# A change to a kernel

A Trainium2 kernel in raw Bass. Each change is traced through the code before it is run; then its result is given, and at the end why.

## The inputs

From the reference program:

~~~python
kernel_name = 'mk_adj_preln_d2_adj_r2_7ee320'
~~~

The reference program's inputs, by name, type and shape:

~~~text
x: float32 [8192, 128]
adj: float32 [8192, 8192]
L0_gnn_W: float32 [128, 128]
L0_gnn_b: float32 [128]
L1_gnn_gcn_w: float32 [128, 128]
L1_gnn_gcn_b: float32 [128]
L1_gnn_ln_g: float32 [128]
L1_gnn_ln_b: float32 [128]
L1_gnn_w_in: float32 [128, 512]
L1_gnn_conv_w: float32 [256, 4]
L1_gnn_conv_b: float32 [256]
L1_gnn_w_xp: float32 [256, 40]
L1_gnn_w_dt: float32 [8, 256]
L1_gnn_b_dt: float32 [256]
L1_gnn_A_log: float32 [256, 16]
L1_gnn_D_skip: float32 [256]
L1_gnn_w_out: float32 [256, 128]
~~~

## The kernel

This version passes the check below. Parts that the changes do not touch are left out, as marked.

~~~python
# ... lines 1 to 3 stand in the diff
P = 128
N = 8192
F = 128
DI = 256
DS = 16
RANK = 8
HALVES = DI // P
STRIP = 1024
NS = N // STRIP
TPS = STRIP // P
BJ = 256
JT = BJ // P
NB = N // BJ
BPS = STRIP // BJ
# ... lines 18 to 23 stand in the diff
ARENA = 25 * STRIP + T + 8
CPS = STRIP // T
CT = T // P
NBC = 2 * DS
RANKS = NBC
LOW = 2 * NBC
KP = LOW + NBC
KD = KP + RANK
CONV = 4
LN_EPS = 1e-5
DEG_EPS = 1e-9
HSB = 10
# ... lines 36 to 44 stand in the diff
S1B = 3
CSB = 3
SPARED = 3
F32 = mybir.dt.float32
# ... lines 49 to 55 left out
def chunk_at(g, stage):
    k, n = divmod(g - stage, DS)
    return k if n == 0 and 0 <= k < NCH else None
def build(nc, adj, x, w0t, b0, gcn_w, gcn_b, ln_g, ln_b, w_in, conv_rows, conv_b, w_x, w_dt, b_dt, a_log, d_skip,
# ... lines 60 to 70 left out
    loads += [("C", k, p) for k in (0, 1) for p in pairs_of[k]]
    loads += [("C", k, p) for k in (2, 3) for p in pairs_of[k][BPS // 2:]]
    loads += [("C", k, p) for k in range(4, NCH) for p in pairs_of[k]]
# ... lines 74 to 80 stand in the diff
        slot_of.append(slot)
    adds_at, blocks_at = {}, {}
# ... lines 83 to 91 left out
    adds_per_strip = NB - 1
# ... lines 93 to 95 left out
    for q, (phase, i, _) in enumerate(loads):
# ... lines 97 to 102 left out
    FIRST_SLOT, LAST_SLOT = GCN, DS * (NCH - 1) + STORE + 1
    slots = list(range(FIRST_SLOT - 1, LAST_SLOT))
    products = {g: [] for g in slots}
    units = {k: [(k, p, j) for p in pairs_of[k] for j in range(PJ)] for k in range(NCH)}
    ahead = BPS // 2 * PJ
# ... lines 108 to 127 stand in the diff
    for g in range(FIRST_SLOT, LAST_SLOT):
        for stage, kinds in ((GCN, ["gcn"]), (OUT, ["out"]), (TRANSPOSE, ["tr"]), (XZ, ["xz0"]), (XZ + 1, ["xz1"]),
                             (XZ + 2, ["xz2"]), (XZ + 3, ["xz3"]), (DBC, ["dbc"]), (DT, ["dt0"]),
# ... lines 131 to 134 left out
    misc_at = {key: m for m, key in enumerate(misc)}
    with ExitStack() as ctx:
        def sb(name, shape, dt=F32):
            return ctx.enter_context(nc.sbuf_tensor(name, shape, dt))
        def sem(name):
            return ctx.enter_context(nc.semaphore(name))
        ring = sb("ring", [P, RING, BLOCK])
# ... lines 142 to 147 left out
        adj_parts = nc.alloc_sbuf_tensor_at("adj_parts", [P, 2, 2, STRIP], F32R, offset=arena_offset + 4 * N)
# ... lines 149 to 151 left out
        def work(cols):
            top[0] += cols
            assert top[0] <= ARENA
            return arena[:, top[0] - cols:top[0]]
# ... lines 156 to 158 left out
        rowacc = [work(BLOCK) for _ in range(2)]
        top[0] = after_xs
        s0 = work(STRIP)
# ... lines 162 to 167 stand in the diff
            for d in dims:
                size *= d
            v = work(size)
# ... lines 171 to 173 left out
        s1 = [work2(T) for _ in range(S1B)]
        gbuf = work2(CT, F)
# ... lines 176 to 179 left out
        bcv = work2(T)
# ... lines 181 to 188 left out
        yg = work2(HALVES, T)
        x1t = work2(CT, F)
        parts = [sb(f"parts{i}", [KD, T], F32R) for i in range(2)]
        ident = sb("ident", [P, P])
        pick = sb("pick", [KP, NBC], F32R)
        ones = sb("ones", [P, 1])
# ... lines 195 to 197 left out
        gb_sb = sb("gb_sb", [P, F])
# ... lines 199 to 201 left out
        cols_sb = sb("cols_sb", [P, 3, HALVES])
# ... lines 203 to 209 left out
        stats = sb("stats", [P, TPS, 6])
        mv = sb("mv", [P, TPS, 2])
        base = sb("base", [P, TPS])
        minus_half = sb("minus_half", [P, TPS])
        rstd = sb("rstd", [P, TPS])
        nmr = sb("nmr", [P, TPS])
        ps = ctx.enter_context(nc.psum_tensor("ps", [P, 8, MM], F32))
        acc0 = [ps[:, 0:2, :], ps[:, 2:4, :]]
        ps_deg = ps[:, 4, 0:TPS]
# ... lines 219 to 221 left out
        y_ps = ps[:, 0:2, :]
        misc_ps = ps[:, 7, :]
# ... lines 224 to 230 stand in the diff
        consts_done = sem("consts_done")
        wdt_low = sem("wdt_low")
        wdt_placed = sem("wdt_placed")
        wdt_ready = sem("wdt_ready")
# ... lines 235 to 245 stand in the diff
        part_ready = sem("part_ready")
        layer0_sum = sem("layer0_sum")
# ... lines 248 to 250 left out
        x1_out = [sem(f"x1_out{i}") for i in range(2)]
        l1_staged = sem("l1_staged")
        l1_out = sem("l1_out")
        l1_back = [sem(f"l1_back{i}") for i in range(S1B)]
# ... lines 255 to 260 left out
        pieces_done = sem("pieces_done")
        s1_ready = sem("s1_ready")
# ... lines 263 to 274 stand in the diff
        c_out = sem("c_out")
        c_in = [sem(f"c_in{i}") for i in range(CSB)]
# ... lines 277 to 284 left out
        nsum_done = sem("nsum_done")
        y_free = sem("y_free")
        yg_ready = sem("yg_ready")
        x1t_in = sem("x1t_in")
        out_done = sem("out_done")
        NORM_C = 2 * NS
# ... lines 291 to 293 left out
        def rows(v, n):
            return v.rearrange("p (t f) -> p t f", t=n)
        def halves(v):
# ... lines 297 to 302 stand in the diff
            eng.wait_ge(misc_free, misc_at[kind, k] + 1)
        QUADS = DS // 4
        QUAD_CHUNKS = NCH - SPARED
        def sums(k, n):
            if k < QUAD_CHUNKS:
                return QUADS * k + n // 4 + 1
            return QUADS * QUAD_CHUNKS + DS // 2 * (k - QUAD_CHUNKS) + n // 2 + 1
# ... lines 310 to 321 left out
        def _(sp):
            def load(q):
                _, i, s = loads[q]
                old = last_in_slot[q]
                if old is not None:
                    if old in adds_at:
                        sp.wait_ge(adds_done, adds_at[old])
                    if old in blocks_at:
                        sp.wait_ge(blocks_done, blocks_at[old])
                    if old in pieces_at:
                        sp.wait_ge(lo_ready, pieces_at[old])
                    sp.wait_ge(ring_in[slot_of[q]], 16 * (turn_of[q] - 1))
# ... lines 334 to 343 stand in the diff
                for b in range(BPS):
                    if i:
                        sp.wait_ge(adds_done, adds_per_strip * i)
                        sp.wait_ge(diag_done, i)
                        sp.wait_ge(diag_in[b], 16 * i)
                    sp.dma_start(diag[:, b, :], adj[BPS * i + b, i]).then_inc(diag_in[b], 16)
# ... lines 350 to 352 left out
            q = first_c
            for g in slots:
# ... lines 355 to 360 stand in the diff
                        sp.wait_ge(c_in[pair % CSB], 16 * (pair // CSB))
                    sp.dma_start(csb[pair % CSB], c_dram[k:k + 1, n * T:(n + 2) * T].rearrange("a (n t) -> a n t", n=2)
                                 .to_broadcast([P, 2, T])).then_inc(c_in[pair % CSB], 16)
# ... lines 364 to 368 left out
        def _(pool):
            nc.gpsimd.memset(wdt_sb[:, :], 0.0).then_inc(cleared, 1)
            nc.gpsimd.memset(wx_sb[:, :, RANKS:LOW], 0.0).then_inc(cleared, 1)
# ... lines 372 to 391 stand in the diff
                        pool.wait_ge(dbu_done, DS * (k - 1))
                    pool.wait_ge(dt_ready, k + 1)
                    pool.wait_ge(u_ready, k + 1)
# ... lines 395 to 401 stand in the diff
                    buf = hs[g % HSB]
                    pool.wait_ge(state_saved, g + 1)
                    pool.wait_ge(c_in[g // 2 % CSB], 16 * (g // (2 * CSB) + 1))
                    c_row = csb[g // 2 % CSB][:, g % 2:g % 2 + 1, :].to_broadcast([P, HALVES, T])
                    nc.gpsimd.tensor_tensor(buf, buf, c_row, ALU.mult).then_inc(mult_done, 1)
                    k, n = divmod(g, DS)
                    if k < QUAD_CHUNKS and n % 4 == 2 and n >= 6:
# ... lines 409 to 411 left out
                        nc.gpsimd.tensor_tensor(first, first, second, ALU.add).then_inc(quad_done, 1)
# ... lines 413 to 425 left out
        def _(dve):
            steps = [0]
            def step(ins):
                steps[0] += 1
                ins.then_inc(dve_step, 1)
                dve.wait_ge(dve_step, steps[0])
            powers = [0]
            def tile_stats(tiles, first=0):
                for t, v in enumerate(tiles, first):
                    ins = nc.vector.bn_stats(stats[:, t, :], v)
                return ins
# ... lines 437 to 451 stand in the diff
                for r, c in ((0, 0), (RANKS, 0), (LOW, LOW)):
                    nc.vector.tensor_copy(pick[r:r + NBC, :], ident[r:r + NBC, c:c + NBC])
                ranks = slice(RANKS, RANKS + RANK)
                step(nc.vector.tensor_copy(wdt_parts[ranks, :], wdt_sb[ranks, :]))
                nc.vector.tensor_tensor(l1_stage[ranks, 0:DI], wdt_sb[ranks, :], wdt_parts[ranks, :].bitcast(F32),
                                        ALU.subtract).then_inc(wdt_low, 1)
# ... lines 458 to 467 left out
            def scale_h0(i):
                dve.wait_ge(pow_done, powers[0])
                deg = dcol[:, i * TPS:(i + 1) * TPS]
                nc.vector.tensor_copy(deg, rstd[:, :]).then_inc(norm_ready, 1)
                dve.wait_ge(norm_ready, powers[0])
                hv = rows(h0[:, i * STRIP:(i + 1) * STRIP], TPS)
                nc.vector.tensor_tensor(hv, hv, deg.unsqueeze(2).to_broadcast([P, TPS, F]),
                                        ALU.mult).then_inc(h0_ready, 1)
            total_adds = 0
            for i in range(NS):
                order = [("ring", load_at["A", i, s]) for s in pass_a_order(i)] + [("diag", b) for b in range(BPS)]
                def arrived(where):
# ... lines 480 to 486 stand in the diff
                    dve.wait_ge(fold_done, i - 1)
                acc = rowacc[i % 2]
                first, second = arrived(order[0]), arrived(order[1])
                total_adds += 1
                nc.vector.tensor_tensor(acc, first, second, ALU.add).then_inc(adds_done, 1)
                for n, where in enumerate(order[2:]):
# ... lines 493 to 496 left out
                    if n == 4:
                        if i == 1:
                            constants()
                        if i == 2:
                            dve.wait_ge(wdt_placed, 16)
                            nc.vector.tensor_copy(wdt_parts[:, :], wdt_sb[0:KD, :]).then_inc(wdt_ready, 1)
                        dve.wait_ge(xs_in[i % 2], 16 * (i // 2 + 1))
# ... lines 504 to 515 stand in the diff
                buf, blk = r % 2, r // JT
                if a == 0:
                    s = loads[q][2]
                    dve.wait_ge(h_hi_ready, 2 * (blk + 1))
                    for layer, h in enumerate((h0, h1)):
                        nc.vector.tensor_tensor(h_parts[:, blk % 2, layer, 1, :],
                                                h[:, JT * s * F:JT * (s + 1) * F],
# ... lines 523 to 529 stand in the diff
                if stage == 0 and n:
                    dve.wait_ge(layer0_sum, n)
# ... lines 532 to 544 left out
                if stage == 3:
                    dve.wait_ge(xs_in[n % 2], 16 * (NS // 2 + n // 2 + 1))
                    if n >= 2:
                        dve.wait_ge(x1_out[n % 2], 16 * (n // 2))
                    if n:
                        dve.wait_ge(normed, NS + n)
# ... lines 551 to 553 left out
                tiles = [tile_of(x1[n % 2], t) for t in range(TPS)]
                if stage == 4:
# ... lines 556 to 564 stand in the diff
                strip_pieces = [(load_at["B", i, s], a) for s in reversed(range(BPS * (i + 1), NB)) for a in range(JT)]
                for m, (q, a) in enumerate(strip_pieces):
                    if r >= 2:
                        dve.wait_ge(pieces_done, r - 1)
# ... lines 569 to 575 stand in the diff
                    if handover[k] != g:
# ... lines 577 to 584 stand in the diff
                        nc.vector.tensor_copy(s1[k % S1B], sums_in).then_inc(s1_ready, 1)
                if 0 <= g < NCH * DS:
                    k, n = divmod(g, DS)
# ... lines 588 to 590 left out
                    if g:
                        dve.wait_ge(scan_done, 2 * g - 1)
# ... lines 593 to 598 stand in the diff
                    if g >= HSB:
                        k_old, n_old = divmod(g - HSB, DS)
                        if k_old < QUAD_CHUNKS and n_old % 4:
                            dve.wait_ge(quad_done, (g - HSB) // 4 + 1)
                        else:
                            dve.wait_ge(nsum_done, sums(k_old, n_old))
                    dve.wait_ge(dbu_done, g + 1)
# ... lines 606 to 653 stand in the diff
                        last = nc.tensor.matmul(acc[:, c, :], tile_of(h, JT * s + a),
                                                blk[:, (c * JT + a) * MM:(c * JT + a + 1) * MM],
                                                start=start and a == 0, stop=stop and a == JT - 1)
                return last
            pe.wait_ge(consts_done, 3)
            def diagonal(i):
                pe.wait_ge(h0_ready, i + 1)
                for b in range(BPS):
                    pe.wait_ge(diag_in[b], 16 * (i + 1))
# ... lines 663 to 676 stand in the diff
                if i >= 2:
                    pe.wait_ge(part_ready, i - 1)
# ... lines 679 to 726 left out
            for n, i in enumerate(reversed(range(NS - 2)), 1):
# ... lines 728 to 730 left out
                for m, (s, a) in enumerate(strip_pieces):
                    start, stop = m == 0, m == len(strip_pieces) - 1
                    pe.wait_ge(hi_ready, r + 1)
                    pe.wait_ge(h_lo_ready, 2 * (r // JT + 1))
                    last = split_product(acc0[i % 2], r, a, 0, start, stop)
                    if stop:
                        last.then_inc(layer0_sum, 1)
                    if start:
                        pe.wait_ge(l1_staged, n)
# ... lines 740 to 742 left out
                        through_w(n, i + 1)
            through_w(NS - 1, 0)
# ... lines 745 to 751 stand in the diff
                            pe.wait_ge(normed, NORM_C - k // 2)
                        else:
                            pe.wait_ge(s1_ready, k - 1)
                    last = nc.tensor.matmul(acc_c[k % 2] if k >= 2 else y_ps[:, k, :], tile_of(h1, PJ * p + j),
                                            blk[:, j * T:(j + 1) * T],
                                            start=first and j == 0, stop=last_p and j == PJ - 1)
                    if j == PJ - 1:
                        last.then_inc(blocks_done, 1)
            def use_misc(key):
                if misc_at[key]:
                    pe.wait_ge(misc_free, misc_at[key])
                return misc_ps
            c_products(products[FIRST_SLOT - 1])
# ... lines 765 to 771 stand in the diff
                    nc.tensor.matmul(b_ps[(g + 1) % 2], pick[:, nn:nn + 1].to_broadcast([KP, P]), pv[0:KP, :],
                                     start=True, stop=True).then_inc(b_ready, 1)
                for n in range(QUADS):
                    k = chunk_at(g, 4 * n + QSUM[n])
# ... lines 776 to 782 stand in the diff
                        last.then_inc(nsum_done, 1)
                G, odd = divmod(g - NSUM, 2)
                if not odd and QUAD_CHUNKS * DS // 2 <= G < NCH * DS // 2:
# ... lines 786 to 792 stand in the diff
                                                    start=pair == 0 and j == 0,
                                                    stop=pair == DS // 2 - 1 and j == 1)
                    last.then_inc(nsum_done, 1)
                k = chunk_at(g, GCN)
                if k is not None:
                    pe.wait_ge(s1_ready, k + 1)
                    m_ps = use_misc(("gcn", k))
                    for t in range(CT):
                        last = nc.tensor.matmul(m_ps[:, t * F:(t + 1) * F], s1[k % S1B][:, t * P:(t + 1) * P],
                                                gw_sb[:, :], start=True, stop=True)
                    last.then_inc(misc_full, 1)
                k = chunk_at(g, OUT)
                if k is not None:
                    pe.wait_ge(yg_ready, k + 1)
                    m_ps = use_misc(("out", k))
                    for t in range(CT):
                        for h in range(HALVES):
                            last = nc.tensor.matmul(m_ps[:, t * F:(t + 1) * F], yg[:, h, t * P:(t + 1) * P],
# ... lines 811 to 819 left out
                for c in range(2 * HALVES):
                    k = chunk_at(g, XZ + c)
                    if k is not None:
                        evacuated(pe, "tr", k)
                        m_ps = use_misc((f"xz{c}", k))
                        if c < HALVES:
                            pe.wait_ge(halo_done, k + 1)
                            pe.wait_ge(w_conv_ready, 1)
                            for tap in range(CONV):
                                last = nc.tensor.matmul(m_ps, w_conv[:, tap, c * P:(c + 1) * P],
                                                        h_t[:, 1 + tap:1 + tap + T],
                                                        start=tap == 0, stop=tap == CONV - 1)
                        else:
                            last = nc.tensor.matmul(m_ps, w_in_sb[:, c * P:(c + 1) * P], h_t[:, CONV:CONV + T],
                                                    start=True, stop=True)
                        last.then_inc(misc_full, 1)
                k = chunk_at(g, DBC)
                if k is not None:
                    pe.wait_ge(u_ready, k + 1)
                    m_ps = use_misc(("dbc", k))
                    for h in range(HALVES):
                        last = nc.tensor.matmul(m_ps[0:KD, :], wx_sb[:, h, :], u[k % 2][:, h, :],
                                                start=h == 0, stop=h == HALVES - 1)
                    last.then_inc(misc_full, 1)
                for h in range(HALVES):
# ... lines 845 to 851 stand in the diff
                c_products(products[g])
        @block.scalar
        def _(act):
# ... lines 855 to 861 left out
            def normalise(src, dst, n, func):
                for t in range(n):
                    last = nc.scalar.activation(dst[t], src[t], func, bias=nmr[:, t:t + 1], scale=rstd[:, t:t + 1])
                last.then_inc(normed, 1)
# ... lines 866 to 896 left out
            def high_part(r, q, a):
                buf, blk = r % 2, r // JT
                if r >= 2:
                    act.wait_ge(pieces_done, r - 1)
                if a == 0:
                    s = loads[q][2]
                    for layer, h in enumerate((h0, h1)):
                        if layer:
                            act.wait_ge(normed, NS + NS - s // BPS)
# ... lines 906 to 912 stand in the diff
                act.wait_ge(norm_ready, 2 * NS + n + 1)
# ... lines 914 to 917 left out
                act.dma_start(x1_dram[:, i * STRIP:(i + 1) * STRIP], x1[n % 2]).then_inc(x1_out[n % 2], 16)
# ... lines 919 to 926 left out
            def move_layer1(n, i):
# ... lines 928 to 936 left out
                act.dma_start(upper1_dram[:, i * STRIP:(i + 1) * STRIP], l1_stage).then_inc(l1_out, 16)
            layer1_input(0)
            r = 0
            for n, i in enumerate(reversed(range(NS - 2)), 1):
                strip_pieces = [(load_at["B", i, s], a) for s in reversed(range(BPS * (i + 1), NB)) for a in range(JT)]
                for m, (q, a) in enumerate(strip_pieces):
# ... lines 943 to 946 left out
                    if m == 7:
# ... lines 948 to 956 stand in the diff
                act.wait_ge(misc_full, misc_at[key] + 1)
                src = misc_of(*key)[0:dst.shape[0], :]
                nc.scalar.activation(dst, src, ACT.Identity if more else ACT.Copy, **more)\
                    .then_inc(misc_free, 1)
            for g in range(FIRST_SLOT, LAST_SLOT):
# ... lines 962 to 966 left out
                if 0 <= g + 2 < NCH * DS:
# ... lines 968 to 970 left out
                    for h in range(HALVES):
# ... lines 972 to 979 stand in the diff
                k = chunk_at(g, LOAD_X1)
                if k is not None:
                    act.wait_ge(out_done, 16 * k)
                    act.dma_start(x1t, rows(x1_dram[:, k * T:(k + 1) * T], CT)).then_inc(x1t_in, 16)
                k = chunk_at(g, BIAS)
# ... lines 985 to 995 stand in the diff
                        evacuated(act, "tr", k - 1)
                        nc.scalar.activation(h_t[:, 1:CONV], h_t[:, T + 1:T + CONV], ACT.Copy).then_inc(halo_done, 1)
# ... lines 998 to 1013 left out
                if k is not None:
                    evacuated(act, "xz1", k)
                    nc.scalar.activation(u[k % 2], cv, ACT.Silu).then_inc(u_ready, 1)
                    evacuated(act, "xz3", k)
# ... lines 1018 to 1029 stand in the diff
                    k = chunk_at(g, DT + h)
                    if k is not None:
                        if k >= 2 and h == 0:
                            act.wait_ge(w_ready, k - 1)
                        evacuate((f"dt{h}", k), dt[k % 2][:, h, :], bias=cols_sb[:, 1, h:h + 1], scale=1.0)
                k = chunk_at(g, SOFTPLUS)
# ... lines 1036 to 1041 stand in the diff
                    act.dma_start(rows(out[:, k * T:(k + 1) * T], CT), x1t).then_inc(out_done, 16)
            act.wait_ge(out_done, 16 * NCH)
def kernel(x, adj, L0_gnn_W, L0_gnn_b, L1_gnn_gcn_w, L1_gnn_gcn_b, L1_gnn_ln_g, L1_gnn_ln_b, L1_gnn_w_in,
# ... lines 1045 to 1083 left out
~~~

## The check

Each version is built for the chip and then run in the instruction-level simulator with its race detector on. The run must end, and the outputs must be finite and agree with the reference within bounds. A version can fail by a data race, a semaphore race, a deadlock, NaN or inf, wrong values, a read of memory that it has not written, or a refusal by the build. The simulator fills memory that was never written with NaN and refuses most reads of bytes that still belong to an earlier tile.

## Change 1, to the kernel above

~~~diff
--- before.py
+++ after.py
@@ -1,3 +1,4 @@
+import itertools
 from contextlib import ExitStack
 import concourse.bass as bass
 from concourse import mybir
@@ -18,6 +19,7 @@
 BLOCK = JT * STRIP
 MM = 512
 RING = 7
+RING_A = RING + 1
 RING_C = 5
 T = 512
 NCH = N // T
@@ -36,9 +38,9 @@
 AHEAD = 12
 KEPT = 1
 DEGREE = 1
-GCN, BIAS, STATS, POWER, NORMALISE = -24, -23, -21, -21, -19
-TRANSPOSE, XZ, SILU, DBC, SPLIT = -13, -12, -7, -6, -5
-DT, SOFTPLUS, WEIGHTED_U = -4, -3, -2
+GCN, BIAS, STATS, AGGREGATE, NORMALISE = -24, -23, -22, -18, -17
+TRANSPOSE, XZ, SILU, DBC, SPLIT = -13, -12, -8, -7, -6
+DT, SOFTPLUS, WEIGHTED_U = -5, -4, -3
 QSUM, NSUM = (9, 9, 9, 7), 6
 LOAD_X1, SKIP, GATE, OUT, RESIDUAL, STORE = 22, 20, 21, 30, 31, 32
 PJ = 2 * JT
@@ -74,7 +76,7 @@
     load_at = {key: q for q, key in enumerate(loads)}
     slot_of, turn_of, last_in_slot = [], [], []
     for phase, _, _ in loads:
-        slot = (slot_of[-1] + 1) % (RING_C if phase == "C" else RING) if slot_of else 0
+        slot = (slot_of[-1] + 1) % {"A": RING_A, "B": RING, "C": RING_C}[phase] if slot_of else 0
         earlier = [q for q, other in enumerate(slot_of) if other == slot]
         last_in_slot.append(earlier[-1] if earlier else None)
         turn_of.append(len(earlier) + 1)
@@ -108,20 +110,20 @@
     products[FIRST_SLOT - 1] = units[2][:ahead] + units[3][:ahead] + units[0]
     rest = units[1] + units[2][ahead:] + units[3][ahead:] + [unit for k in range(4, NCH) for unit in units[k]]
     handover = {0: FIRST_SLOT}
-    end = DS * (NCH - 1) + GCN
+    end = DS * (NCH - 1) + GCN - 1
     n, due = 0, 0.0
     for g in range(FIRST_SLOT, end):
-        due += 1 if g < DT else (len(rest) - n - due) / (end - g)
+        due += (len(rest) - n - due) / (end - g) if g > DBC else n < len(units[1])
         while due >= 1 - 1e-6 and n < len(rest):
             k, p, j = rest[n]
             last = (p, j) == (pairs_of[k][-1], PJ - 1)
-            if k > 3 and g < handover.get(k - 2, end) or last and g + 1 < DS * (k - S1B) + GCN + 3:
+            if k > 3 and g < handover.get(k - 2, end) or last and g + 2 < DS * (k - S1B) + GCN + 6:
                 break
             products[g].append(rest[n])
             n, due = n + 1, due - 1
             if last:
-                handover[k] = g + 1
-                assert g + 1 <= DS * k + GCN
+                handover[k] = g + 2
+                assert g + 2 <= DS * k + GCN
     assert n == len(rest)
     block_end = {load_at["C", k, p]: g for g in slots for k, p, _ in products[g]}
     misc = []
@@ -162,6 +164,7 @@
         pre = work(STRIP)
         x1 = [work(STRIP) for _ in range(2)]
         l1_stage = work(STRIP)
+        eighth = work(BLOCK)
         top[0] = 0
         def work2(*dims):
             size = 1
@@ -224,7 +227,7 @@
         b_ps = [ps[:, 6, :], ps[:, 4, :]]
         dbu_ps = [ps[:, 5:7, :], ps[:, 5:3:-1, :]]
         weights_in = sem("weights_in")
-        ring_in = [sem(f"ring_in{i}") for i in range(RING)]
+        ring_in = [sem(f"ring_in{i}") for i in range(RING_A)]
         diag_in = [sem(f"diag_in{i}") for i in range(BPS)]
         xs_in = [sem(f"xs_in{i}") for i in range(2)]
         cleared = sem("cleared")
@@ -235,11 +238,13 @@
         a_done = sem("a_done")
         dve_step = sem("dve_step")
         adds_done = sem("adds_done")
+        rows_summed = sem("rows_summed")
         blocks_done = sem("blocks_done")
         diag_done = sem("diag_done")
         fold_done = sem("fold_done")
         base_ready = sem("base_ready")
         pow_done = sem("pow_done")
+        pool_step = sem("pool_step")
         norm_ready = sem("norm_ready")
         normed = sem("normed")
         h0_ready = sem("h0_ready")
@@ -263,12 +268,13 @@
         misc_full = sem("misc_full")
         misc_free = sem("misc_free")
         relu_done = sem("relu_done")
+        stats_done = sem("stats_done")
         halo_done = sem("halo_done")
         w_conv_ready = sem("w_conv_ready")
         u_ready = sem("u_ready")
         sz_ready = sem("sz_ready")
         bc_high = sem("bc_high")
-        parts_ready = sem("parts_ready")
+        c_copied = sem("c_copied")
         dt_ready = sem("dt_ready")
         w_ready = sem("w_ready")
         b_ready = sem("b_ready")
@@ -297,6 +303,8 @@
             return v.rearrange("p (h c) -> p h c", c=MM)
         def piece_of(blk, a):
             return blk.rearrange("p (c a m) -> p a c m", c=CPS, a=JT)[:, a]
+        def slot_block(slot):
+            return ring[:, slot, :] if slot < RING else eighth
         def misc_of(kind, k):
             return misc_ps
         def evacuated(eng, kind, k):
@@ -334,10 +342,10 @@
                 if loads[q][0] == "C":
                     strip, c = divmod(i, CPS)
                     rows_in = adj[2 * s:2 * s + 2, strip, :, c * JT * T:(c + 1) * JT * T]
-                    sp.dma_start(ring[:, slot_of[q], :].rearrange("p (s a) -> p s a", s=2),
+                    sp.dma_start(slot_block(slot_of[q]).rearrange("p (s a) -> p s a", s=2),
                                  rows_in.rearrange("s p a -> p s a")).then_inc(ring_in[slot_of[q]], 16)
                 else:
-                    sp.dma_start(ring[:, slot_of[q], :], adj[s, i]).then_inc(ring_in[slot_of[q]], 16)
+                    sp.dma_start(slot_block(slot_of[q]), adj[s, i]).then_inc(ring_in[slot_of[q]], 16)
             for i in range(NS):
                 for s in pass_a_order(i):
                     load(load_at["A", i, s])
@@ -355,6 +363,8 @@
                 pair = (g + 4) // 2
                 if g % 2 == 0 and 0 <= pair < NCH * DS // 2:
                     k, n = divmod(2 * pair, DS)
+                    if pair == 0:
+                        sp.wait_ge(s1_ready, 2)
                     sp.wait_ge(c_out, 16 * (k + 1))
                     if pair >= CSB:
                         sp.wait_ge(mult_done, 2 * (pair - CSB) + 2)
@@ -372,20 +382,36 @@
             nc.gpsimd.memset(ones[:, :], 1.0).then_inc(consts_done, 1)
             nc.gpsimd.memset(minus_half[:, :], -0.5).then_inc(consts_done, 1)
             nc.gpsimd.memset(state[:, :, :], 0.0).then_inc(consts_done, 1)
-            def power(m, cols):
+            pool_steps = itertools.count(1)
+            def norm_scale(m, cols):
                 pool.wait_ge(base_ready, m + 1)
                 if m == 0:
                     pool.wait_ge(consts_done, 3)
                 else:
                     pool.wait_ge(norm_ready, m)
-                nc.gpsimd.tensor_tensor(rstd[:, 0:cols], base[:, 0:cols], minus_half[:, 0:cols],
-                                        ALU.pow).then_inc(pow_done, 1)
-            for m in range(3 * NS):
-                power(m, TPS)
+                nc.gpsimd.tensor_scalar(nmr[:, 0:cols], mv[:, 0:cols, 0], -1.0, None, ALU.mult)
+                nc.gpsimd.tensor_scalar(base[:, 0:cols], mv[:, 0:cols, 1], LN_EPS, None, ALU.add)\
+                    .then_inc(pool_step, 1)
+                pool.wait_ge(pool_step, next(pool_steps))
+                nc.gpsimd.tensor_tensor(rstd[:, 0:cols], base[:, 0:cols], minus_half[:, 0:cols], ALU.pow)\
+                    .then_inc(pow_done, 1)
+                pool.wait_ge(pow_done, m + 1)
+                nc.gpsimd.tensor_tensor(nmr[:, 0:cols], nmr[:, 0:cols], rstd[:, 0:cols], ALU.mult)\
+                    .then_inc(norm_ready, 1)
+            def degree_scale(m):
+                pool.wait_ge(base_ready, m + 1)
+                pool.wait_ge(consts_done, 3)
+                pool.wait_ge(norm_ready, m)
+                nc.gpsimd.tensor_tensor(rstd[:, :], base[:, :], minus_half[:, :], ALU.pow).then_inc(pow_done, 1)
+            for i in range(NS):
+                norm_scale(2 * i, TPS)
+                degree_scale(2 * i + 1)
+            for n in range(NS):
+                norm_scale(2 * NS + n, TPS)
             for g in range(FIRST_SLOT, LAST_SLOT):
-                normed_chunk = chunk_at(g, POWER)
-                if normed_chunk is not None:
-                    power(3 * NS + normed_chunk, CT)
+                k = chunk_at(g, AGGREGATE)
+                if k is not None:
+                    norm_scale(3 * NS + k, CT)
                 k = chunk_at(g, WEIGHTED_U)
                 if k is not None:
                     if k >= 2:
@@ -395,7 +421,7 @@
                     nc.gpsimd.tensor_tensor(w[k % 2], dt[k % 2], u[k % 2], ALU.mult).then_inc(w_ready, 1)
                 k = chunk_at(g, GATE)
                 if k is not None:
-                    pool.wait_ge(y_free, k + 1)
+                    pool.wait_ge(y_free, HALVES * (k + 1))
                     pool.wait_ge(sz_ready, k + 1)
                     nc.gpsimd.tensor_tensor(yg, yg, sz[k % 2], ALU.mult).then_inc(yg_ready, 1)
                 if 0 <= g < NCH * DS:
@@ -437,15 +463,14 @@
             def norm_stats(tiles, taken=0):
                 n = len(tiles)
                 step(tile_stats(tiles[taken:], taken))
+                aggregate(n)
+            def aggregate(n):
+                if powers[0]:
+                    dve.wait_ge(norm_ready, powers[0])
                 for t in range(n):
                     ins = nc.vector.bn_aggr(mv[:, t, :], stats[:, t, :])
-                step(ins)
+                ins.then_inc(base_ready, 1)
                 powers[0] += 1
-                nc.vector.tensor_scalar(base[:, 0:n], mv[:, 0:n, 1], LN_EPS, None, ALU.add).then_inc(base_ready, 1)
-            def norm_bias(n):
-                dve.wait_ge(pow_done, powers[0])
-                nc.vector.scalar_tensor_tensor(nmr[:, 0:n], mv[:, 0:n, 0], -1.0, rstd[:, 0:n],
-                                               ALU.mult, ALU.mult).then_inc(norm_ready, 1)
             def constants():
                 dve.wait_ge(weights_in, 16 * n_weights)
                 dve.wait_ge(consts_done, 3)
@@ -480,7 +505,7 @@
                     kind, q = where
                     if kind == "ring":
                         dve.wait_ge(ring_in[slot_of[q]], 16 * turn_of[q])
-                        return ring[:, slot_of[q], :]
+                        return slot_block(slot_of[q])
                     dve.wait_ge(diag_in[q], 16 * (i + 1))
                     return diag[:, q, :]
                 if i >= 2:
@@ -504,12 +529,12 @@
                         if i:
                             dve.wait_ge(normed, i)
                         norm_stats([tile_of(xs[i % 2], t) for t in range(TPS)])
-                    if n == 6:
-                        norm_bias(TPS)
                     v = arrived(where)
                     dve.wait_ge(adds_done, total_adds)
                     total_adds += 1
                     nc.vector.tensor_tensor(acc, acc, v, ALU.add).then_inc(adds_done, 1)
+                dve.wait_ge(adds_done, total_adds)
+                nc.vector.tensor_tensor(piece_of(acc, 0), piece_of(acc, 0), piece_of(acc, 1), ALU.add).then_inc(rows_summed, 1)
             degree_base(NS - 1)
             scale_h0(NS - 1)
             def low_part(r, q, a):
@@ -523,7 +548,7 @@
                                                 h_parts[:, blk % 2, layer, 0, :].bitcast(F32), ALU.subtract)\
                             .then_inc(h_lo_ready, 1)
                 dve.wait_ge(hi_ready, r + 1)
-                nc.vector.tensor_tensor(halves(adj_parts[:, buf, 1, :]), piece_of(ring[:, slot_of[q], :], a),
+                nc.vector.tensor_tensor(halves(adj_parts[:, buf, 1, :]), piece_of(slot_block(slot_of[q]), a),
                                         halves(adj_parts[:, buf, 0, :].bitcast(F32)), ALU.subtract).then_inc(lo_ready, 1)
             def complete(n, stage):
                 i = NS - 1 - n
@@ -556,9 +581,7 @@
                     tile_stats(tiles[:TPS // 2])
                 if stage == 5:
                     norm_stats(tiles, TPS // 2)
-                if stage == 6:
-                    norm_bias(TPS)
-            for stage in range(7):
+            for stage in range(6):
                 complete(0, stage)
             r = 0
             for n, i in enumerate(reversed(range(NS - 2)), 1):
@@ -569,7 +592,7 @@
                     low_part(r, q, a)
                     r += 1
                     complete(n, m)
-            for stage in range(7):
+            for stage in range(6):
                 complete(NS - 1, stage)
             for g in range(FIRST_SLOT, LAST_SLOT):
                 for k in range(NCH):
@@ -577,8 +600,12 @@
                         continue
                     dve.wait_ge(blocks_done, blocks_at[load_at["C", k, pairs_of[k][-1]]])
                     sums_in = acc_c[k % 2] if k >= 2 else y_ps[:, k, :]
-                    if k < CPS * (NS - 1):
-                        dve.wait_ge(l1_back[k % S1B], 16 * (k // S1B + 1))
+                    if k < CPS:
+                        dve.wait_ge(l1_staged, NS - 1)
+                        nc.vector.tensor_tensor(s1[k % S1B], sums_in, l1_stage[:, k * T:(k + 1) * T], ALU.add)\
+                            .then_inc(s1_ready, 1)
+                    elif k < CPS * (NS - 1):
+                        dve.wait_ge(l1_back[k % S1B], 16 * ((k - CPS) // S1B + 1))
                         nc.vector.tensor_tensor(s1[k % S1B], sums_in, s1[k % S1B], ALU.add).then_inc(s1_ready, 1)
                     else:
                         dve.wait_ge(misc_full, misc_at["gcn", k - S1B] + 1)
@@ -593,6 +620,51 @@
                     nc.vector.tensor_tensor(dbu_ps[g % 2], w[k % 2],
                                             b_ps[g % 2].unsqueeze(1).to_broadcast([P, HALVES, T]), ALU.mult)\
                         .then_inc(dbu_done, 1)
+                k = chunk_at(g, BIAS)
+                if k is not None:
+                    dve.wait_ge(misc_full, misc_at["gcn", k] + 1)
+                    if k:
+                        dve.wait_ge(misc_full, misc_at["tr", k - 1] + 1)
+                    nc.vector.tensor_tensor(gbuf, rows(misc_of("gcn", k), CT),
+                                            gb_sb[:, :].unsqueeze(1).to_broadcast([P, CT, F]), ALU.add)\
+                        .then_inc(misc_free, 1)
+                for t in range(CT):
+                    k = chunk_at(g, STATS + t)
+                    if k is not None:
+                        if t == 0:
+                            dve.wait_ge(normed, NORM_C + k)
+                            dve.wait_ge(relu_done, k + 1)
+                        ins = nc.vector.bn_stats(stats[:, t, :], gbuf[:, t, :])
+                        if t == CT - 1:
+                            ins.then_inc(stats_done, 1)
+                k = chunk_at(g, AGGREGATE)
+                if k is not None:
+                    dve.wait_ge(stats_done, k + 1)
+                    aggregate(CT)
+                k = chunk_at(g, SPLIT)
+                if k is not None:
+                    dve.wait_ge(bc_high, k + 1)
+                    low = parts[k % 2][LOW:KD, :]
+                    nc.vector.tensor_tensor(low, misc_of("dbc", k)[LOW:KD, :], low.bitcast(F32), ALU.subtract)\
+                        .then_inc(misc_free, 1)
+                for h in range(HALVES):
+                    k = chunk_at(g, SKIP + h)
+                    if k is None:
+                        continue
+                    if h == 0:
+                        dve.wait_ge(nsum_done, sums(k, DS - 1))
+                        if k:
+                            dve.wait_ge(misc_full, misc_at["out", k - 1] + 1)
+                    nc.vector.scalar_tensor_tensor(yg[:, h, :], u[k % 2][:, h, :], cols_sb[:, 2, h:h + 1],
+                                                   y_ps[:, h, :], ALU.mult, ALU.add).then_inc(y_free, 1)
+                k = chunk_at(g, RESIDUAL)
+                if k is not None:
+                    dve.wait_ge(misc_full, misc_at["out", k] + 1)
+                    dve.wait_ge(x1t_in, 16 * (k + 1))
+                    nc.vector.tensor_tensor(x1t, rows(misc_of("out", k), CT), x1t, ALU.add)\
+                        .then_inc(misc_free, 1)
+                if 0 <= g < NCH * DS:
+                    k, n = divmod(g, DS)
                     dve.wait_ge(da_ready, g + 1)
                     if k:
                         dve.wait_ge(state_saved, g - DS + 1)
@@ -606,48 +678,11 @@
                     for h in range(HALVES):
                         nc.vector.tensor_tensor_scan(hs[g % HSB][:, h, :], da[g % 3][:, h, :], dbu_ps[g % 2][:, h, :],
                                                      state[:, h, n:n + 1], ALU.mult, ALU.add).then_inc(scan_done, 1)
-                k = chunk_at(g, BIAS)
-                if k is not None:
-                    dve.wait_ge(misc_full, misc_at["gcn", k] + 1)
-                    if k:
-                        dve.wait_ge(misc_full, misc_at["tr", k - 1] + 1)
-                    nc.vector.tensor_tensor(gbuf, rows(misc_of("gcn", k), CT),
-                                            gb_sb[:, :].unsqueeze(1).to_broadcast([P, CT, F]), ALU.add)\
-                        .then_inc(misc_free, 1)
-                k = chunk_at(g, STATS)
-                if k is not None:
-                    dve.wait_ge(normed, NORM_C + k)
-                    dve.wait_ge(relu_done, k + 1)
-                    norm_stats([gbuf[:, t, :] for t in range(CT)])
-                k = chunk_at(g, NORMALISE)
-                if k is not None:
-                    norm_bias(CT)
-                k = chunk_at(g, SPLIT)
-                if k is not None:
-                    dve.wait_ge(bc_high, k + 1)
-                    low = parts[k % 2][LOW:KD, :]
-                    nc.vector.tensor_tensor(low, bcv[LOW:KD, :], low.bitcast(F32), ALU.subtract)\
-                        .then_inc(parts_ready, 1)
-                k = chunk_at(g, SKIP)
-                if k is not None:
-                    dve.wait_ge(nsum_done, sums(k, DS - 1))
-                    if k:
-                        dve.wait_ge(misc_full, misc_at["out", k - 1] + 1)
-                    for h in range(HALVES):
-                        ins = nc.vector.scalar_tensor_tensor(yg[:, h, :], u[k % 2][:, h, :], cols_sb[:, 2, h:h + 1],
-                                                             y_ps[:, h, :], ALU.mult, ALU.add)
-                    ins.then_inc(y_free, 1)
-                k = chunk_at(g, RESIDUAL)
-                if k is not None:
-                    dve.wait_ge(misc_full, misc_at["out", k] + 1)
-                    dve.wait_ge(x1t_in, 16 * (k + 1))
-                    nc.vector.tensor_tensor(x1t, rows(misc_of("out", k), CT), x1t, ALU.add)\
-                        .then_inc(misc_free, 1)
         @block.tensor
         def _(pe):
             def arrived(q):
                 pe.wait_ge(ring_in[slot_of[q]], 16 * turn_of[q])
-                return ring[:, slot_of[q], :]
+                return slot_block(slot_of[q])
             def product(acc, h, s, blk, start, stop):
                 for a in range(JT):
                     for c in range(STRIP // MM):
@@ -663,14 +698,13 @@
                     last = product(acc0[i % 2], h0, BPS * i + b, diag[:, b, :], i == 0 and b == 0, b == BPS - 1)
                 last.then_inc(diag_done, 1)
             def fold(i):
-                pe.wait_ge(adds_done, adds_per_strip * (i + 1))
+                pe.wait_ge(rows_summed, i + 1)
                 if i:
                     pe.wait_ge(h0_ready, i)
                 for t in range(TPS):
-                    for a in range(JT):
-                        col = (t // CT * JT + a) * MM + t % CT * P
-                        last = nc.tensor.matmul(ps_deg[:, t:t + 1], rowacc[i % 2][:, col:col + P], ones[:, :],
-                                                start=a == 0, stop=a == JT - 1)
+                    col = t // CT * JT * MM + t % CT * P
+                    last = nc.tensor.matmul(ps_deg[:, t:t + 1], rowacc[i % 2][:, col:col + P], ones[:, :],
+                                            start=True, stop=True)
                 last.then_inc(fold_done, 1)
             for i in range(NS):
                 lower = [s for s in pass_a_order(i) if s < BPS * i]
@@ -745,7 +779,7 @@
             def c_products(mms):
                 for k, p, j in mms:
                     q = load_at["C", k, p]
-                    blk = arrived(q) if j == 0 else ring[:, slot_of[q], :]
+                    blk = arrived(q) if j == 0 else slot_block(slot_of[q])
                     first, last_p = p == pairs_of[k][0], p == pairs_of[k][-1]
                     if first and j == 0:
                         if k <= 3:
@@ -765,7 +799,7 @@
             for g in range(FIRST_SLOT, LAST_SLOT):
                 if 0 <= g + 1 < NCH * DS:
                     kk, nn = divmod(g + 1, DS)
-                    pe.wait_ge(parts_ready, kk + 1)
+                    evacuated(pe, "dbc", kk)
                     if g + 1 >= 2:
                         pe.wait_ge(scan_done, HALVES * g)
                     pv = parts[kk % 2]
@@ -776,7 +810,7 @@
                     if k is not None and k < QUAD_CHUNKS:
                         pe.wait_ge(quad_done, QUADS * k + n + 1)
                         if n == 0 and k:
-                            pe.wait_ge(y_free, k)
+                            pe.wait_ge(y_free, HALVES * k)
                         for h in range(HALVES):
                             last = nc.tensor.matmul(y_ps[:, h, :], ident[:, :], hs[(DS * k + 4 * n) % HSB][:, h, :],
                                                     start=n == 0, stop=n == QUADS - 1)
@@ -786,7 +820,7 @@
                     pair = G % (DS // 2)
                     pe.wait_ge(mult_done, 2 * G + 2)
                     if pair == 0:
-                        pe.wait_ge(y_free, G // (DS // 2))
+                        pe.wait_ge(y_free, HALVES * (G // (DS // 2)))
                     for j in range(2):
                         for h in range(HALVES):
                             last = nc.tensor.matmul(y_ps[:, h, :], ident[:, :], hs[(2 * G + j) % HSB][:, h, :],
@@ -845,7 +879,8 @@
                     k = chunk_at(g, DT + h)
                     if k is not None:
                         pe.wait_ge(wdt_ready, 1)
-                        pe.wait_ge(parts_ready, k + 1)
+                        evacuated(pe, "dbc", k)
+                        pe.wait_ge(c_copied, k + 1)
                         m_ps = use_misc((f"dt{h}", k))
                         nc.tensor.matmul(m_ps, wdt_parts[:, h * P:(h + 1) * P], parts[k % 2][:, :],
                                          start=True, stop=True).then_inc(misc_full, 1)
@@ -906,7 +941,7 @@
                         nc.scalar.activation(h_parts[:, blk % 2, layer, 0, :], h[:, JT * s * F:JT * (s + 1) * F],
                                              ACT.Copy).then_inc(h_hi_ready, 1)
                     act.wait_ge(ring_in[slot_of[q]], 16 * turn_of[q])
-                nc.scalar.activation(halves(adj_parts[:, buf, 0, :]), piece_of(ring[:, slot_of[q], :], a),
+                nc.scalar.activation(halves(adj_parts[:, buf, 0, :]), piece_of(slot_block(slot_of[q]), a),
                                      ACT.Copy).then_inc(hi_ready, 1)
             def layer1_input(n):
                 i = NS - 1 - n
@@ -948,9 +983,6 @@
                         layer1_input(n)
             move_layer1(NS - 2, 0)
             layer1_input(NS - 1)
-            for b in range(2):
-                act.wait_ge(x1_out[b], 16 * NS // 2)
-            act.wait_ge(l1_out, 16 * (NS - 1))
             act.wait_ge(w_done, NS)
             act.wait_ge(normed, NORM_C)
             def evacuate(key, dst, **more):
@@ -972,8 +1004,12 @@
                         last = nc.scalar.activation(da[(g + 2) % 3][:, h, :], dt[k % 2][:, h, :], ACT.Exp,
                                                     scale=a_sb[:, h, n:n + 1])
                     last.then_inc(da_ready, 1)
-                for k in range(CPS * (NS - 1)):
-                    if max(handover[k] - 2, FIRST_SLOT) == g:
+                if g == TRANSPOSE:
+                    for b in range(2):
+                        act.wait_ge(x1_out[b], 16 * NS // 2)
+                    act.wait_ge(l1_out, 16 * (NS - 1))
+                for k in range(CPS, CPS * (NS - 1)):
+                    if max(handover[k] - 4, TRANSPOSE) == g:
                         if k >= S1B:
                             act.wait_ge(misc_full, misc_at["gcn", k - S1B] + 1)
                         act.dma_start(s1[k % S1B], upper1_dram[:, k * T:(k + 1) * T]).then_inc(l1_back[k % S1B], 16)
@@ -985,11 +1021,6 @@
                 if k is not None:
                     evacuated(act, "gcn", k)
                     nc.scalar.activation(gbuf, gbuf, ACT.Relu).then_inc(relu_done, 1)
-                k = chunk_at(g, NORMALISE)
-                if k is not None:
-                    act.wait_ge(norm_ready, 3 * NS + k + 1)
-                    g4 = [gbuf[:, t, :] for t in range(CT)]
-                    normalise(g4, g4, CT, ACT.Identity)
                 k = chunk_at(g, TRANSPOSE)
                 if k is not None:
                     if k:
@@ -1018,12 +1049,14 @@
                     nc.scalar.activation(sz[k % 2], sz[k % 2], ACT.Silu).then_inc(sz_ready, 1)
                 k = chunk_at(g, DBC)
                 if k is not None:
+                    act.wait_ge(misc_full, misc_at["dbc", k] + 1)
                     if k:
-                        act.wait_ge(parts_ready, k)
+                        evacuated(act, "dbc", k - 1)
                         act.wait_ge(c_out, 16 * k)
-                    evacuate(("dbc", k), bcv[0:KD, :])
-                    evacuated(act, "dbc", k)
-                    nc.scalar.activation(parts[k % 2][:, :], bcv[0:KD, :], ACT.Copy).then_inc(bc_high, 1)
+                    nc.scalar.activation(parts[k % 2][:, :], misc_of("dbc", k)[0:KD, :], ACT.Copy).then_inc(bc_high, 1)
+                    nc.scalar.activation(bcv[0:2 * DS, :], misc_of("dbc", k)[0:2 * DS, :], ACT.Copy)\
+                        .then_inc(c_copied, 1)
+                    act.wait_ge(c_copied, k + 1)
                     act.dma_start(c_dram[k:k + 1, :].rearrange("a (n t) -> (a n) t", n=DS), bcv[DS:2 * DS, :])\
                         .then_inc(c_out, 16)
                 for h in range(HALVES):
@@ -1036,6 +1069,11 @@
                 if k is not None:
                     evacuated(act, "dt1", k)
                     nc.scalar.activation(dt[k % 2], dt[k % 2], ACT.Softplus).then_inc(dt_ready, 1)
+                k = chunk_at(g, NORMALISE)
+                if k is not None:
+                    act.wait_ge(norm_ready, 3 * NS + k + 1)
+                    g4 = [gbuf[:, t, :] for t in range(CT)]
+                    normalise(g4, g4, CT, ACT.Identity)
                 k = chunk_at(g, STORE)
                 if k is not None:
                     evacuated(act, "out", k)
~~~

### Trace

1. Hunks in order.
- Constants: `RING_A = 8`, stages moved, POWER dropped, AGGREGATE added.
- Slots: per-phase modulus.
- Products: new pacing, `handover = g + 2`.
- Arena: `eighth`, 2048 columns.
- Semaphores: `rows_summed`, `pool_step`, `stats_done`, `c_copied` in; `parts_ready` out.
- `slot_block` replaces ring indexing.
- SP: pair 0 waits `s1_ready` 2.
- Pool: `norm_scale` and `degree_scale`; GATE counts halves.
- DVE: `aggregate`, row pre-add, s1 from `l1_stage` for k<2, small stages moved before the scan.
- PE: fold, dbc and y_free waits.
- ACT: x1_out/l1_out waits moved to slot -13, s1 loads start at k=2, dbc evacuation direct from PSUM, NORMALISE moved to the slot's end.

2. Slots. A has NS·(NB-BPS) = 8·28 = 224 loads by pass structure, so the last takes slot 7. The first B load takes (7+1)%7 = 1. `earlier` scans all history, so `turn_of` and `last_in_slot` remain right, and `ring_in` has 8 entries. Every printed ring reader uses `slot_block`. The arena's first lines are left out. `eighth` follows `l1_stage`; s0+pre+x1+l1_stage is 5 strips past `after_xs`, while `rowacc` spans 4. So `eighth` lies past `rowacc`, disjoint during pass A, and the assert in `work` guards the total.

3. Does the schedule assert? With PJ=4 and a lower-triangle pass C, strip i has 2(i+1) pairs: `units[1]` has 8 units. From g=-24, one per slot places them at -24..-17, so `handover[1]` = -15 <= -8. From g=-6 about 544 units spread over 221 slots, 2.46 per slot. Chunk 2's remaining 8 end at g=-3: handover -1 <= 8. Chunk 3 ends at 0: handover 2. Chunk 7 would end near 46, where `g + 2 >= 46` holds. Chunk 14 ends near 189 against 200. Chunk 15 ends by g=214, handover 216 <= 216. Skipped units remain in `due`, so the list is exhausted.

4. s1 loads. ACT now loads k=2..13. Index 2 gets k=2 first and DVE waits 16·(0//3+1)=16; k=3 uses index 0, wait 16; k=5 uses index 2, wait 32. Counts match. The load of k waits for gcn k-3 at `handover-4`. The rule `g + 2 >= DS*(k-S1B)+GCN+6` puts that at least two slots after that gcn, so ACT cannot block ahead of it.

5. k=0 and 1 read `l1_stage` directly, after `l1_staged` reaches 7. `move_layer1(NS - 2, 0)` is the seventh move and holds strip 0, so columns k·512 are the right ones. Can something overwrite `l1_stage` first? SP's csb load waits `s1_ready` 2, and also `c_out`, which ACT raises after its slot -13 waits. Before -13 the printed writers touch s1 and gbuf, the first two `work2` allocations at the arena's bottom. `l1_stage` and x1 follow xs, s0 and pre, beyond those 2048 columns. Later ACT writes, including h_t, follow the waits. The exact buffer over `l1_stage` is in omitted lines.

6. Norm chain. `aggregate` waits `norm_ready >= powers`, writes mv, raises `base_ready`. Pool writes nmr and base, waits `pool_step`, does pow, waits `pow_done` m+1, multiplies, and raises `norm_ready`. First trip m=0; then degree m=1, whose `norm_ready` DVE raises in `scale_h0`; last A m=15; B m=16..23; C from 24. ACT's final wait `3 * NS + k + 1` agrees. Each Pool core rereads only its own partitions.

7. Suspicion: DVE lost `norm_bias` and its `pow_done` wait, so could `degree_base` overwrite base while Pool still uses it? That body is left out. The degree pow overwrites `rstd`, which ACT's normalise reads, and Pool has only `base_ready` to order this. The passing version therefore needs `normed` before that `base_ready`. ACT normalises after `norm_ready`, which is after Pool's last use of base. The order follows unless an earlier write within the hidden body precedes that wait.

Overwriting nmr and rstd later: B and C have `normed` waits before `base_ready`.

8. Row sums. `dve.wait_ge(adds_done, total_adds)` precedes the pre-add. piece 0 is columns c·1024+m; fold's col is `t // CT * JT * MM + t % CT * P`: t=0 gives 0, t=5 gives 1152, t=7 gives 1408. These match. PE waits `rows_summed` i+1; `fold_done` i-1 protects rowacc reuse.

9. dbc. ACT reads bank 7 twice; DVE SPLIT begins after `bc_high`, overlapping the bcv copy. DVE takes partitions 64..103, ACT partitions 0..31. The Trainium skill's PSUM page states collisions are per bank and 32-partition quadrant, so quadrants 2-3 against 0 are clean. SPLIT frees misc, but the bcv copy may still run; the next misc user is dt0 at residue 11 (dbc is 9, nothing at 10), and it waits `c_copied`. bcv reuse waits `c_out` 16·k. SPLIT has one PSUM input, legal.

10. y_free doubled. The waits in Pool GATE and both PE sites become `HALVES *`. An omitted ACT wait before writing u might still count singles; the da ring of three requires scans through g-1 before its Exp. u for k+2 is written at relative slot 24, after scan 23, whereas DVE's SKIP is at 20 and 21 in order. Thus the read is finished even so.

11. Deadlock from SKIP before the scan? For chunks 13 and 14, PE's last pair is at relative slot 20 and needs `mult_done` for slot 15 and b's scans through 19. DVE has issued all those before waiting at 20. Quad chunks finish at 19. AGGREGATE: Pool waits for DVE in the same slot, and DVE's path there needs only earlier Pool work. PE dbc at -7 needs u from ACT at -8; softplus at -4 precedes w at -3 and Exp at -2. STATS runs -22..-19, aggregate at -18 waits `stats_done`, normalise -17, transpose -13. All run forward.

12. Weighing: no fault is established. The riskiest new access is Pool's write of base against the next `degree_base`, closed by inference from the `normed` requirement on rstd; next is the direct `l1_stage` read, closed by `sp.wait_ge(s1_ready, 2)`. The omitted layout leaves some risk of a data race. The forecast is a pass.

Verdict before the run: it passes the check (chance of passing: 81 in 100).

### Result

The version passed the check. It also gave the right result on a Trainium2 chip.

## Why change 1 passed

A near version failed with a data race:

~~~text
PsumBankConflict: PSUM bank conflict (core 0): PE WRITE(ps) and the earlier Activation READ(ps) both use PSUM bank 7, partitions 0-31, and nothing orders them: the earlier instruction is Activation instruction #660 and engine PE is only synchronized with Activation instructions through #659.
Prior Instruction I-16945 : ACT Activation out=[dt.float32@arena_set+7684:[[26120, 32], [1, 512]]] in=[dt.float32@ps_set+3584:[[4096, 32], [1, 512]], 0, 1, 0] func=ActivationFunctionType.Copy  update:S[c_copied]++1
[cut]
~~~

From that version to this one:

~~~diff
--- before.py
+++ after.py
@@ -39,9 +39,9 @@
 KEPT = 1
 DEGREE = 1
-GCN, BIAS, STATS, AGGREGATE, NORMALISE = -25, -24, -23, -19, -18
-TRANSPOSE, XZ, SILU, DBC, SPLIT = -14, -13, -8, -7, -6
+GCN, BIAS, STATS, AGGREGATE, NORMALISE = -24, -23, -22, -18, -17
+TRANSPOSE, XZ, SILU, DBC, SPLIT = -13, -12, -8, -7, -6
 DT, SOFTPLUS, WEIGHTED_U = -5, -4, -3
 QSUM, NSUM = (9, 9, 9, 7), 6
-LOAD_X1, SKIP, GATE, OUT, RESIDUAL, STORE = 22, 20, 22, 30, 31, 32
+LOAD_X1, SKIP, GATE, OUT, RESIDUAL, STORE = 22, 20, 21, 30, 31, 32
 PJ = 2 * JT
 S1B = 3
@@ -881,4 +881,5 @@
                         pe.wait_ge(wdt_ready, 1)
                         evacuated(pe, "dbc", k)
+                        pe.wait_ge(c_copied, k + 1)
                         m_ps = use_misc((f"dt{h}", k))
                         nc.tensor.matmul(m_ps, wdt_parts[:, h * P:(h + 1) * P], parts[k % 2][:, :],
~~~

The change lets the dbc product leave PSUM bank 7 through three readers: ACT's copy into `parts`, ACT's copy into `bcv[0:2 * DS, :]`, and DVE's SPLIT. Only SPLIT raises `misc_free`, and it starts after `bc_high`, which the first copy raises. So `misc_free` proves nothing about the second copy.

The next writer of bank 7 is dt0: dbc is issued at stage -7, dt0 at -5, and no other misc product falls between. The line that keeps it right is `pe.wait_ge(c_copied, k + 1)` before the dt matmul.

The near version lacked that wait, and its message fits: a PE write of bank 7, partitions 0-31, against Activation #660, a Copy that updates `c_copied`, with PE synchronized only through #659. That #659 is the `bc_high` copy, and the PE write dt0, is likely; the message prints neither. The moved stage constants leave dt0 as the next misc user in both.

The rule, from the PSUM page and the message, is that two engines may not touch one bank and quadrant unordered. SPLIT on partitions 64-103 beside ACT on 0-31 uses other quadrants. The earlier kernel had a single PSUM reader, `evacuate(("dbc", k), bcv[0:KD, :])`, whose completion raised `misc_free`; DVE read `bcv`.

The trace in hindsight. Step 9 decided it: it saw that `misc_free` can rise while the bcv copy still runs, found dt0 as the next user and named `c_copied`. Step 3's recount holds: 544 units over 221 slots, chunk 15 ending at 214 with handover 216.

Step 12 ranked Pool's base write and the `l1_stage` read above bank 7, though the near version broke at bank 7.

Step 7 rested on the left-out `degree_base`, step 5 partly on the left-out arena layout and `move_layer1`, step 10 on an omitted scan wait. The pass settles those doubts for the simulator, and the separate chip run gave the right result.

To carry over. When one evacuation of a PSUM bank is split among several readers, check that the bank's next writer waits for every reader, not only for the one that raises the "free" semaphore.
